# A change to a kernel

A Trainium2 kernel in raw Bass. Each change is traced through the code before it is run; then its result is given, and at the end why.

## The inputs

From the reference program:

~~~python
kernel_name = 'mk_decoder_preln_d2_seqx_r8_778fd9'
~~~

The reference program's inputs, by name, type and shape:

~~~text
x: float32 [128, 64, 128]
ctx_1024: float32 [128, 64, 128]
mask_Bx1xS2_bk0: bool [128, 1, 64]
L0_attn_wq: float32 [128, 128]
L0_attn_bq: float32 [128]
L0_attn_wk: float32 [64, 128]
L0_attn_bk: float32 [64]
L0_attn_wv: float32 [64, 128]
L0_attn_bv: float32 [64]
L0_attn_wo: float32 [128, 128]
L0_attn_bo: float32 [128]
L0_attn_ln_g: float32 [128]
L0_attn_ln_b: float32 [128]
L0_xattn_Wq: float32 [128, 128]
L0_xattn_bq: float32 [128]
L0_xattn_Wk: float32 [128, 128]
L0_xattn_bk: float32 [128]
L0_xattn_Wv: float32 [128, 128]
L0_xattn_bv: float32 [128]
L0_xattn_We: float32 [128, 256]
L0_xattn_be: float32 [128]
L0_ffn_gamma: float32 [128]
L0_ffn_beta: float32 [128]
L0_ffn_w_q: float32 [2048, 128]
L0_ffn_keys: float32 [8, 32, 2, 128]
L0_ffn_key_in: float32 [1024, 128]
L0_ffn_key_out: float32 [1024, 128]
L1_attn_q_w: float32 [128, 128]
L1_attn_q_b: float32 [128]
L1_attn_k_w: float32 [128, 128]
L1_attn_k_b: float32 [128]
L1_attn_v_w: float32 [128, 128]
L1_attn_v_b: float32 [128]
L1_attn_o_w: float32 [128, 128]
L1_attn_o_b: float32 [128]
L1_xattn_W_out: float32 [128, 128]
L1_xattn_scale: float32 []
L1_xattn_log_C: float32 []
L1_ffn_router_w: float32 [128, 8]
L1_ffn_up_w: float32 [8, 128, 512]
L1_ffn_down_w: float32 [8, 512, 128]
~~~

## The kernel

This version passes the check below. Parts that the changes do not touch are left out, as marked.

~~~python
from contextlib import ExitStack
import numpy as np
import concourse.bass as bass
from concourse import mybir
P = 128
SEQ = 64
HEADS = 16
DH = P // HEADS
PAIRS = HEADS // 2
SETS = 2
PER_SET = HEADS // SETS
PARTS = 3
MASK_ROWS = SEQ + 2 * PARTS
EPS = 1e-5
# ... lines 15 to 22 left out
GROUP = 4
# ... lines 24 to 33 left out
X = mybir.AxisListType.X
# ... lines 35 to 41 left out
ROWS = ("bv0", "bo0", "g0", "b0", "bv1", "bo1")
# ... lines 43 to 45 left out
class Tile:
    def __init__(self, t, u, pair):
        self.t, self.u, self.pair = t, u, pair
    def now(self, base=0):
        return self.t + (base + 1)
    def before(self, n, base=0):
        return self.t + (base + 1 - n)
    def ahead(self, n, base, tiles):
        if isinstance(self.t, int):
            return min(self.t + n, tiles - 1) + base + 1
# ... lines 56 to 61 stand in the diff
    eng.wait_ge(sem, value)
def tile_col(block, T):
    return block.rearrange("p (t o) -> p t o", o=1)[:, T.t, :]
def staggered(nc, eng, tiles, segments, unrolled=0):
    lag = max(l for l, _ in segments)
    peel = max(lag + 2 + lag % 2, unrolled)
    for s in range(peel):
        for l, seg in segments:
            if s >= l:
                seg(Tile(s - l, (s - l) % 2, (s - l) // 2))
    with nc.Fori(peel // 2, tiles // 2, engines=[eng.engine]) as i:
        for u in range(2):
            for l, seg in segments:
                seg(Tile(2 * i + (u - l), (u - l) % 2, i + (u - l) // 2))
    for s in range(tiles, tiles + lag):
# ... lines 77 to 82 stand in the diff
    NG = NT // GROUP
    with ExitStack() as es:
        def sb(name, shape, dt=F32):
            return es.enter_context(nc.sbuf_tensor(name, shape, dt))
        def sem(name):
            return es.enter_context(nc.semaphore(name))
# ... lines 89 to 106 left out
        st_all = sb("st_all", [P, NT, 6])
        rs = sb("rstd", [P, NT])
        t64 = sb("t64", [P, 8, NT])
# ... lines 110 to 114 left out
        less_half = sb("less_half", [P, GROUP])
        moment = sb("moments", [P, 2, 3, GROUP])
        rs_bn, less_mean_bn = sb("rstd_bn", [P, NT]), sb("less_mean_bn", [P, NT])
# ... lines 118 to 122 left out
        def R(name):
            a = ROWS.index(name) * P
            return row[:, a:a + P]
# ... lines 126 to 132 left out
        big = work_space.enter_context(nc.sbuf_tensor("big", [P, 2 * MOE * HID], F32))
        work = work_space.enter_context(nc.sbuf_tensor("work", [P, WORK], F32))
        o_all = big[:, 0:NT * P].rearrange("p (t d) -> p t d", d=P)
# ... lines 136 to 181 left out
        def group_cols(block):
            return block.rearrange("p (g t) -> p g t", t=GROUP)
        top[0] = 0
        xng, aTg = group_buffer(), group_buffer()
# ... lines 186 to 300 left out
        gates_of = t64[:, 0:8, :].rearrange("p n t -> p (n t)")[:, 0:2 * QUAD * MOE].rearrange("p (u t n) -> p u t n", u=2, t=QUAD)
# ... lines 302 to 308 left out
        xs_g, o_g, xT_g, cT_g = by_group(xs), by_group(o_all), by_group(xTt), by_group(cTt)
        rs_g, mean_g = group_cols(rs[:, :]), group_cols(mv[:, 0, :])
# ... lines 311 to 316 left out
        x_stats, moment_step, moment_seen, moments_ready = sem("x_stats"), sem("moment_step"), sem("moment_seen"), sem("moments_ready")
# ... lines 318 to 320 left out
        phase = sem("phase_ready")
# ... lines 322 to 324 left out
        qb_ready, kc_ready, kx_ready, vb_ready = sem("qb_ready"), sem("kc_ready"), sem("kx_ready"), sem("vb_ready")
        s_done, mx_ready, less_max, probs_ready = sem("scores_done"), sem("max_ready"), sem("less_max"), sem("probs_ready")
        turned, turned_ready = sem("probsT_done"), sem("probsT_ready")
        sT_done, tanh_done, pv_done = sem("scoresT_done"), sem("tanh_done"), sem("pv_done")
        pre_ready, res_ready = sem("less_mean_ready"), sem("residual_ready")
# ... lines 330 to 339 stand in the diff
            sem("xscores_done"), sem("xmax_ready"), sem("xnegmax_ready"), sem("xprobs_ready"), sem("xprobsT_raw"),
            sem("xprobsT_ready"), sem("xout_done"), sem("rden_ready"), sem("xrec_ready"))
        bn_done = sem("bn_done")
        xb_ready, sim_done, v8_ready, d_ready, ex_ready = (
# ... lines 344 to 362 left out
        PHASE = dict(attn0=1, norm0=2, out0=3, cross0=4, memory=5, attn1=6, cross1=7, routing=8, experts=9)
        NORM = dict(attn0=0, out0=NT, cross0=NT + NG, attn1=NT + 2 * NG, cross1=2 * NT + 2 * NG, routing=3 * NT + 2 * NG)
        ATTN = dict(attn0=0, attn1=NT, cross1=2 * NT)
        OUTT = dict(attn1=0, cross1=NT)
        PROJ = dict(out0=0, attn1=NG, cross1=NG + NT)
# ... lines 368 to 372 left out
        def _(sp):
# ... lines 374 to 394 left out
            sp.wait_ge(phase, PHASE["norm0"])
# ... lines 396 to 399 left out
            sp.wait_ge(phase, PHASE["attn1"])
            sp.dma_start(up_w, up.rearrange("e p h -> p e h")).then_inc(experts_in, 16)
            sp.dma_start(down_w, down.rearrange("e (c p) d -> p e c d", p=P)).then_inc(experts_in, 16)
            sp.wait_ge(phase, PHASE["cross1"])
# ... lines 404 to 415 left out
            def spread_gates(T):
                sp.wait_ge(rows_out, T.step(16, 16))
                for e in range(MOE):
                    need(sp, prod_ready, T.step(MOE, e + 1 - SLOTS))
                    sp.dma_start(GB[:, e % SLOTS, :], gate_rows[T.t, e].unsqueeze(0).to_broadcast([P, WIDE])).then_inc(gb_in[e % SLOTS], 16)
# ... lines 421 to 426 left out
        def _(pool):
            pool.memset(less_half[:, :], -0.5)
# ... lines 429 to 435 left out
            pool.tensor_tensor(part_rows, ident[:, 0:PARTS], ident[:, SEQ:SEQ + PARTS], ALU.add)
            pool.tensor_copy(bias_parts[:, 0], R("bv0")).then_inc(bias_step, 1)
            pool.wait_ge(bias_step, 1)
            pool.tensor_tensor(bias_rest[:, 0], R("bv0"), bias_parts[:, 0], ALU.subtract).then_inc(bias_step, 1)
# ... lines 440 to 442 left out
            pool.tensor_tensor(bias_rest[:, 1], bias_rest[:, 0], bias_parts[:, 1], ALU.subtract).then_inc(bias_step, 1)
            pool.wait_ge(bias_step, 4)
            for n, part in enumerate((bias_parts[:, 0], bias_parts[:, 1], bias_rest[:, 1])):
                to = bias_rest[:, 2] if n == 2 else bias_rest[:, 0] if n == 0 else bias_b[:, :]
                ins = pool.tensor_tensor(to, part, part_rows[:, n:n + 1].to_broadcast([P, P]), ALU.mult)
            ins.then_inc(bias_step, 1)
            pool.wait_ge(bias_step, 5)
            pool.tensor_tensor(bias_rest[:, 0], bias_rest[:, 0], bias_rest[:, 2], ALU.add).then_inc(bias_step, 1)
            pool.wait_ge(bias_step, 6)
            pool.tensor_tensor(bias_b[:, :], bias_b[:, :], bias_rest[:, 0], ALU.add).then_inc(bias_ready, 1)
            own_head = C("own_head").unsqueeze(1).unsqueeze(3).to_broadcast([P, 2, PER_SET, SEQ])
            def spread(base):
                def seg(T):
                    u = T.u
                    pool.wait_ge(kc_ready, T.now(base))
                    need(pool, s_done, T.before(2, base))
                    pool.tensor_tensor(KX[:, u].rearrange("p b (h k) -> p b h k", h=PER_SET),
                                       KC[:, u].unsqueeze(2).to_broadcast([P, 2, PER_SET, SEQ]), own_head, ALU.mult)\
                        .then_inc(kx_ready, 1)
                return seg
# ... lines 463 to 473 stand in the diff
                total, apart, square = [moment[:, u, n, :] for n in range(3)]
                def after(n):
                    pool.wait_ge(moment_step, T.step(STAGES, n))
                    pool.sem_inc(moment_seen, 1)
                pool.wait_ge(x_stats, T.now())
                need(pool, bn_xn, T.before(2))
                pool.tensor_tensor(total, st[:, :, 1], st[:, :, 4], ALU.add)
                pool.tensor_tensor(apart, st[:, :, 1], st[:, :, 4], ALU.subtract)
                pool.tensor_tensor(square, st[:, :, 2], st[:, :, 5], ALU.add).then_inc(moment_step, 1)
# ... lines 483 to 485 left out
                pool.tensor_scalar(square, square, 1.0 / P, EPS, ALU.mult, ALU.add).then_inc(moment_step, 1)
# ... lines 487 to 489 left out
                pool.tensor_tensor(square, square, apart, ALU.add).then_inc(moment_step, 1)
                after(4)
                pool.tensor_tensor(rs_of[:, T.t], square, less_half[:, :], ALU.pow).then_inc(moment_step, 1)
                after(5)
                pool.tensor_tensor(less_mean_of[:, T.t], total, rs_of[:, T.t], ALU.mult).then_inc(moment_step, 1)
                after(6)
                pool.sem_inc(moments_ready, 1)
            pool.wait_ge(ones_ready, 1)
            staggered(nc, pool, NG, [(0, moments)])
            pool.wait_ge(phase, PHASE["memory"])
            def candidates(T):
# ... lines 501 to 504 left out
                pool.tensor_tensor(CD[:, :, 0:TOP2 * TOPK].rearrange("p h (i j) -> p h i j", i=TOP2),
                                   x[:, :, 0:TOP2].unsqueeze(3).to_broadcast([P, PH, TOP2, TOPK]),
                                   y.unsqueeze(2).to_broadcast([P, PH, TOP2, TOPK]), ALU.mult)
                pool.tensor_tensor(CD[:, :, TOP2 * TOPK:].rearrange("p h (i j) -> p h i j", i=DEEP),
                                   x[:, :, TOP2:].unsqueeze(3).to_broadcast([P, PH, DEEP, TOP2]),
                                   y[:, :, 0:TOP2].unsqueeze(2).to_broadcast([P, PH, DEEP, TOP2]), ALU.mult).then_inc(cand_ready, 1)
            def terms(T):
# ... lines 512 to 517 left out
                pool.tensor_tensor(IN2, keys_of(u), second, ALU.subtract).then_inc(less_second, 1)
                pool.tensor_tensor(wide, y, second[:, 0], ALU.mult)
                pool.wait_ge(less_second, T.now())
                pool.sem_inc(rank_seen, 1)
                pool.tensor_scalar(IN2, IN2, 0.0, None, ALU.is_ge).then_inc(in2_ready, 1)
                pool.wait_ge(in2_ready, T.now())
                pool.sem_inc(rank_seen, 1)
                pool.tensor_scalar(rest, IN2[:, 0], -1.0, 1.0, ALU.mult, ALU.add).then_inc(far_ready, 1)
# ... lines 526 to 529 left out
            def second_one_hot(T):
                pool.wait_ge(far_ready, T.now())
                pool.wait_ge(top_ready, T.now())
                pool.tensor_tensor(IN2, IN2, hots[:, :, T.u], ALU.subtract).then_inc(hot_ready, 1)
            staggered(nc, pool, NT, [(0, candidates), (1, second_one_hot), (0, terms)])
            pool.wait_ge(phase, PHASE["attn1"])
            staggered(nc, pool, NT, [(0, spread(ATTN["attn1"]))])
            pool.wait_ge(phase, PHASE["cross1"])
            def ctx_values(T):
                u = T.u
                pool.wait_ge(ctx_in[u], T.pair * 16 + 16)
                need(pool, pv_done, T.before(2, ATTN["cross1"]))
                need(pool, w_split, T.before(LATER + 1))
                pool.sem_inc(ctx_seen, 1)
# ... lines 544 to 555 left out
            def lower_weights(T):
                if isinstance(T.t, int) and T.t == 0:
                    pool.wait_ge(w_step, 1)
                pool.wait_ge(vb_ready, T.ahead(LATER, ATTN["cross1"], NT))
                pool.sem_inc(ctx_seen, 1)
                pool.tensor_tensor(w_low_parts[:, T.t], up_parts[:, T.t], w_up_parts[:, T.t], ALU.subtract)
                pool.tensor_tensor(d_low_parts[:, T.t], down_parts[:, T.t], d_up_parts[:, T.t], ALU.subtract).then_inc(w_split, 1)
            staggered(nc, pool, NT, [(0, ctx_values), (LATER, lower_weights)])
        @block.scalar
        def _(act):
# ... lines 566 to 574 left out
            def deviations(n, width=NT):
                act.wait_ge(var_ready, n)
                act.activation(t64[:, 1, 0:width], t64[:, 0, 0:width], ACT.Sqrt).then_inc(std_ready, 1)
            def copy_aT(base, projected, projected_base):
                def seg(T):
                    act.wait_ge(aT_raw, T.now(base))
                    need(act, projected, T.before(2, projected_base))
                    act.activation(aT[:, T.u, :], psA, ACT.Copy).then_inc(aT_ready, 1)
                return seg
            def exps(base):
                def seg(T):
                    act.wait_ge(less_max, T.step(SETS, SETS, base))
                    act.activation(PQ[:, T.u, :], PQ[:, T.u, :], ACT.Exp).then_inc(probs_ready, 1)
                return seg
            def copy_probsT(base, half):
                def seg(T):
                    act.wait_ge(turned, T.step(2, half + 1, base))
                    if half == 0:
                        need(act, pv_done, T.before(2, base))
                    act.activation(PT[:, T.u, half * 512:half * 512 + 512], psPT[:, half, :], ACT.Copy).then_inc(turned_ready, 1)
                return seg
            def copy_k(name):
                base = ATTN[name]
                def seg(T):
                    act.wait_ge(k_done, T.now(base))
                    need(act, kx_ready, T.before(2, base))
                    act.activation(KC[:, T.u].rearrange("p b k -> p (b k)"), psK[name], ACT.Identity, bias=bk_s[:, 0:1]).then_inc(kc_ready, 1)
                return seg
            def copy_q(name):
                base = ATTN[name]
                def seg(T):
                    act.wait_ge(q_done, T.now(base))
                    need(act, s_done, T.before(2, base))
                    act.activation(QT[:, T.u, :], psQ[name], ACT.Identity, bias=bq_s[:, 0:1]).then_inc(qb_ready, 1)
                return seg
            def copy_v(base):
                def seg(T):
                    act.wait_ge(v_done, T.now(base))
                    need(act, pv_done, T.before(2, base))
                    for h in range(2):
                        part = slice(SEQ * h, SEQ * h + SEQ)
                        ins = act.activation(VBp[part, T.u, :, :, h, 0:DH], psV[part, :].rearrange("p (b i d) -> p b i d", b=2, i=PAIRS), ACT.Copy)
                    ins.then_inc(vb_ready, 1)
                return seg
            def turned_output(T):
                act.wait_ge(oT_done, T.now(OUTT["attn1"]))
                need(act, y_done, T.before(2, PROJ["attn1"]))
                act.activation(OT[:, T.u, :], psOT1, ACT.Identity, bias=sc[:, 30:31]).then_inc(oT_ready, 1)
            def scaled_rows(T):
                need(act, aT_raw, T.before(2, NORM["attn0"]))
                act.activation(xn[:, T.u, :], xs[:, T.t, :], ACT.Identity, scale=tile_col(s_in[:, 0, :], T), bias=tile_col(less_mean_q[:, :], T))\
                    .then_inc(pre_ready, 1)
            def copy_oT(base):
                def seg(T):
                    act.wait_ge(oT_done, T.now(base))
# ... lines 630 to 656 stand in the diff
                need(act, e_done, T.before(2))
                act.activation(aTg[:, T.u], psAx, ACT.Copy).then_inc(aT_ready, 1)
            def entangle(T):
                u = T.u
                act.wait_ge(e_done, T.now())
                need(act, xs_done, T.before(2))
                act.activation(ent[:, u], psE, ACT.Tanh, bias=sc[:, 12:13]).then_inc(e_ready, 1)
                act.wait_ge(vT_done, T.now())
                need(act, v_raw, T.before(2))
                act.activation(VT[:, u], psVT, ACT.Identity, bias=K("xbv")).then_inc(vT_ready, 1)
            def x_exps(T):
# ... lines 668 to 674 left out
                for b in range(2):
                    part = slice(SEQ * b, SEQ * b + SEQ)
                    ins = act.activation(PB[part, u, :, part], SX[part, u], ACT.Exp, scale=XSCALE)
# ... lines 678 to 682 left out
            def normed_rows(T):
                act.wait_ge(moments_ready, T.now())
                need(act, bn_raw, T.before(2))
                for t in range(GROUP):
                    ins = act.activation(yg[:, T.u, t, :], xs_g[:, T.t, t, :], ACT.Identity, scale=group_cols(rs_bn[:, :])[:, T.t, t:t + 1],
                                         bias=group_cols(less_mean_bn[:, :])[:, T.t, t:t + 1])
                ins.then_inc(bn_xn, 1)
            def keep_xT(T):
                act.wait_ge(bn_raw, T.now())
                act.activation(xT_g[:, T.t], psBN, ACT.Copy).then_inc(bn_ready, 1)
            staggered(nc, act, NG, [(1, copy_xnT), (3, copy_pT), (2, x_exps), (1, entangle), (6, keep_xT), (5, normed_rows)])
            act.wait_ge(xo_done, NG)
# ... lines 695 to 701 stand in the diff
                act.activation(xb[:, T.u, :], xTt[:, T.t, :], ACT.Identity, scale=sc[:, 13:14], bias=sc[:, 14:15])\
                    .then_inc(xb_ready, 1)
            def key_exps(T):
                need(act, xy_ready, T.before(2))
                act.wait_ge(d_ready, T.now())
                act.wait_ge(best_less_ready, T.now())
                act.activation(EX[:, T.u, 0:BEST + 2 * NS], DIFF[:, T.u], ACT.Exp).then_inc(ex_ready, 1)
            def best_one_hot(T):
                act.wait_ge(d_ready, T.now())
                need(act, scaled_ready, T.before(2))
                act.activation(hots[:, :, T.u], keys_diff(T.u), ACT.Relu, scale=FAR, bias=1.0).then_inc(top_ready, 1)
            def scaled_one_hots(T):
# ... lines 714 to 717 left out
                for h in range(PH):
                    ins = act.activation(one_hot_sides[:, :, :, h, :], one_hots_of(u)[:, :, :, h, :], ACT.Copy, scale=RZ[:, u, h:h + 1])
                ins.then_inc(scaled_ready, 1)
            def below_least(T):
# ... lines 722 to 725 left out
                for h in range(PH):
                    ins = act.activation(psLESS[:, :, h, :], terms_of(u)[:, :, h, :], ACT.Identity, scale=-1.0, bias=T8[:, u, h, TOPK - 1:TOPK])
                ins.then_inc(share_ready, 1)
            def hidden(T):
                need(act, hg_ready, T.before(2))
# ... lines 731 to 742 stand in the diff
            for e in range(0, MOE, 2):
                ins = act.activation(d_up[:, e:e + 2].rearrange("p e c d -> p (e c d)"),
                                     down_w[:, e:e + 2].rearrange("p e c d -> p (e c d)"), ACT.Copy)
            ins.then_inc(w_step, 1)
            act.wait_ge(phase, PHASE["cross1"])
            b2 = ATTN["cross1"]
            def tanhs(T):
                act.wait_ge(sT_done, T.now())
                need(act, pv_done, T.before(2, b2))
                act.activation(PT[:, T.u, :], psST, ACT.Tanh, scale=sc[:, 3:4]).then_inc(tanh_done, 1)
            def bounded_exps(T):
                act.wait_ge(tanh_done, T.now())
# ... lines 755 to 761 stand in the diff
                act.activation(cT_g[:, g], bank, ACT.Copy).then_inc(aT_ready, 1)
            def share_exps(n, tiles):
                act.wait_ge(lg_less_max, n)
                act.activation(le[:, tiles], le[:, tiles], ACT.Exp).then_inc(le_ready, 1)
            for g in range(AHEAD):
                keep_aT(g, psAg[g % 2])
            share_exps(1, slice(0, AHEAD * GROUP))
            def gelu(T, k):
                n = k % RING
                act.wait_ge(up_done, T.step(STEPS, k + 1))
                need(act, h_split, T.step(STEPS, k + 1 - RING))
                act.activation(hid[n], psU[n], ACT.Gelu_apprx_tanh).then_inc(hid_ready, 1)
            def upper_half(T, k):
                n = k % RING
                act.wait_ge(hid_ready, T.step(STEPS, k + 1))
                need(act, down_done, T.step(STEPS, k + 1 - RING))
                act.activation(h_up[:, n], hid[n], ACT.Copy).then_inc(h_up_ready, 1)
            def of(step, k):
                return lambda T: step(T, k)
            def between(T):
                for k in range(1, STEPS):
# ... lines 783 to 787 left out
                    if last_routed(T, k - 1):
                        share_exps(2, slice(AHEAD * GROUP, NT))
            staggered(nc, act, NT // QUAD, [(0, of(gelu, 0)), (0, of(upper_half, 0)), (0, between)], unrolled=BESIDE + 1)
        @block.tensor
        def _(pe):
# ... lines 793 to 804 left out
                def seg(T):
                    pe.wait_ge(xn_ready, T.now(base))
                    need(pe, aT_ready, T.before(len(banks), base))
                    for t in range(GROUP):
                        ins = pe.transpose(banks[T.u % len(banks)][:, t, :], xng[:, T.u, t, :], ident)
                    ins.then_inc(aT_raw, 1)
# ... lines 811 to 813 left out
                def seg(T):
                    pe.wait_ge(xn_ready, T.now(nbase))
                    need(pe, aT_ready, T.before(1, nbase))
                    if name == "attn1":
                        need(pe, qb_ready, T.before(1, base))
                    pe.transpose(psA, xn[:, T.u, :], ident).then_inc(aT_raw, 1)
# ... lines 820 to 822 left out
                def seg(T):
                    pe.wait_ge(aT_ready, T.now(nbase))
                    need(pe, kc_ready, T.before(1, base))
                    if name == "attn0":
                        need(pe, qb_ready, T.before(1, base))
                    else:
                        need(pe, oT_ready, T.before(5, OUTT["attn1"]))
                    pe.matmul(psK[name], w, aT[:, T.u, :], start=True, stop=True).then_inc(k_done, 1)
# ... lines 831 to 833 left out
                def seg(T):
                    pe.wait_ge(aT_ready, T.now(nbase))
                    need(pe, qb_ready, T.before(1, base))
                    if name == "attn0":
                        pe.wait_ge(kc_ready, T.now(base))
                    pe.matmul(psQ[name], w, aT[:, T.u, :], start=True, stop=True).then_inc(q_done, 1)
                return seg
            def project_v(name, nbase, w, bias):
                base = ATTN[name]
                def seg(T):
# ... lines 844 to 847 left out
                    pe.sem_inc(pe_seen, 1)
# ... lines 849 to 859 left out
            def scores(base, causal):
                def seg(T):
# ... lines 862 to 865 left out
                    pe.sem_inc(pe_seen, 1)
# ... lines 867 to 875 left out
            def scoresT(base):
                def seg(T):
                    u = T.u
                    pe.wait_ge(keys_in[u], T.pair * 16 + 16)
                    pe.wait_ge(aT_ready, T.now(NORM["cross1"]))
                    need(pe, tanh_done, T.before(1))
                    pe.sem_inc(pe_seen, 1)
                    for g in range(SETS):
                        for b in range(2):
                            rows, part = slice(SEQ * g, SEQ * g + SEQ), slice(SEQ * b, SEQ * b + SEQ)
                            ins = pe.matmul(psST[part, g, :].rearrange("p (j k) -> p j k", j=PER_SET), ctx_keys[rows, u, part],
                                            wide_queries[rows, u, :, part], start=True, stop=True)
                    ins.then_inc(sT_done, 1)
                return seg
            def probsT(base, half):
                def seg(T):
                    if half == 0:
                        pe.wait_ge(probs_ready, T.now(base))
                    need(pe, turned_ready, T.step(2, half - 1, base))
                    for n in range(PAIRS // 2):
                        i = half * (PAIRS // 2) + n
                        ins = pe.transpose(psPT[:, half, n * P:n * P + P], PQ[:, T.u, i * P:i * P + P], ident)
                    ins.then_inc(turned, 1)
                return seg
            def values_of_pairs(base):
                def seg(T):
                    u = T.u
                    pe.wait_ge(vb_ready, T.now(base))
                    need(pe, o_ready, T.before(1, base))
                    for i in range(PAIRS):
                        if i % (PAIRS // 2) == 0:
                            pe.wait_ge(turned_ready, T.step(2, i // (PAIRS // 2) + 1, base))
                        for b in range(2):
                            part = slice(SEQ * b, SEQ * b + SEQ)
                            a = i * P + SEQ * b
                            ins = pe.matmul(psOq[part, 2 * i:2 * i + 2, :].rearrange("p h d -> p (h d)"), PT[:, u, a:a + SEQ],
                                            VBp[:, u, b, i].rearrange("p h d -> p (h d)"), start=True, stop=True)
                    ins.then_inc(pv_done, 1)
                return seg
            def values_of_heads(base):
                def seg(T):
                    u = T.u
                    pe.wait_ge(probs_ready, T.now(base))
                    pe.wait_ge(vb_ready, T.now(base))
                    need(pe, o_ready, T.before(1, base))
                    for h in range(HEADS):
                        side = slice(SEQ * (h % 2), SEQ * (h % 2) + SEQ)
                        ins = pe.matmul(psOh[side, h // 2].rearrange("p b d -> p (b d)"), PT[:, u, h * SEQ:h * SEQ + SEQ],
                                        VBh[:, u, h].rearrange("p b d -> p (b d)"), start=True, stop=True)
                    ins.then_inc(pv_done, 1)
                return seg
            def outputT(base, nbase):
                def seg(T):
                    pe.wait_ge(o_ready, T.now(base))
                    if base == ATTN["cross1"]:
                        need(pe, oT_ready, T.before(1, OUTT["cross1"]))
                        pe.sem_inc(pe_seen, 1)
# ... lines 933 to 944 left out
                def seg(T):
                    pe.wait_ge(ready, T.now(rbase))
                    need(pe, y_used, T.before(1, base))
                    if shared is not None:
                        sem, n, sbase = shared
                        pe.wait_ge(sem, T.ahead(n, sbase, NT))
                    to = psXY if base == PROJ["cross1"] else psY
                    pe.matmul(to, src(T.u), w, start=True, stop=True).then_inc(y_done, 1)
                return seg
            b0 = ATTN["attn0"]
            pe.wait_ge(phase, PHASE["attn0"])
# ... lines 956 to 960 left out
            pe.wait_ge(phase, PHASE["out0"])
# ... lines 962 to 968 left out
            pe.wait_ge(phase, PHASE["cross0"])
            pe.wait_ge(ctx_loaded, 16)
            def entangled(T):
# ... lines 972 to 974 left out
                pe.matmul(psE, small[:, A1, :], aTg[:, T.u], start=False, stop=True).then_inc(e_done, 1)
# ... lines 976 to 1012 left out
            pe.wait_ge(phase, PHASE["memory"])
# ... lines 1014 to 1025 left out
            def spread_heads(T):
# ... lines 1027 to 1029 left out
                pe.sem_inc(pe_seen, 1)
# ... lines 1031 to 1049 left out
            pe.wait_ge(phase, PHASE["attn1"])
# ... lines 1051 to 1057 left out
            pe.wait_ge(phase, PHASE["cross1"])
# ... lines 1059 to 1066 left out
            pe.wait_ge(phase, PHASE["routing"])
# ... lines 1068 to 1115 left out
            def down_project(T, k):
# ... lines 1117 to 1120 left out
                pe.wait_ge(h_split, T.step(STEPS, k + 1))
# ... lines 1122 to 1127 left out
            def back(T):
                pe.wait_ge(acc_done, T.step(MOE, MOE))
# ... lines 1130 to 1139 left out
                def seg(T):
                    for k in range(first, last):
                        up_project(T, k)
                        down_project(T, k - RING)
                        routed(T, k)
# ... lines 1145 to 1156 left out
        def _(dve):
            seen = [0]
            def rsqrt(dst, src, width=NT):
                seen[0] += 1
                dve.tensor_scalar(t64[:, 0, 0:width], src, EPS, None, ALU.add).then_inc(var_ready, 1)
                dve.wait_ge(std_ready, seen[0])
                dve.reciprocal(dst, t64[:, 1, 0:width])
                dve.drain()
# ... lines 1165 to 1185 left out
            dve.sem_inc(quantised, 1)
# ... lines 1187 to 1239 left out
            mean, var = mv[:, 0, :], mv[:, 1, :]
# ... lines 1241 to 1267 left out
            dve.sem_inc(phase, 1)
            def quantised_rows(T):
                u = T.u
                dve.wait_ge(pre_ready, T.now())
                dve.sem_inc(x_seen, 1)
                dve.tensor_scalar(xn[:, u, :], xn[:, u, :], MAGIC, -MAGIC, ALU.add, ALU.add).then_inc(xn_step, 1)
                dve.wait_ge(xn_step, T.now())
                dve.tensor_tensor(xn[:, u, :], xn[:, u, :], tile_col(s_in[:, 1, :], T).to_broadcast([P, P]), ALU.mult).then_inc(xn_ready, 1)
            def normed_groups(base):
                def seg(T):
                    need(dve, aT_raw, T.before(2, base))
                    for t in range(GROUP):
                        ins = dve.tensor_scalar(xng[:, T.u, t, :], xs_g[:, T.t, t, :], mean_g[:, T.t, t:t + 1], rs_g[:, T.t, t:t + 1],
                                                ALU.subtract, ALU.mult)
                    ins.then_inc(xn_ready, 1)
                return seg
            def normed_rows(base):
                def seg(T):
                    need(dve, aT_raw, T.before(2, base))
                    dve.tensor_scalar(xn[:, T.u, :], xs[:, T.t, :], tile_col(mv[:, 0, :], T), tile_col(rs[:, :], T), ALU.subtract, ALU.mult)\
                        .then_inc(xn_ready, 1)
                return seg
            def normed_beside_spread(base):
                def seg(T):
                    need(dve, aT_raw, T.before(2, base))
                    dve.scalar_tensor_tensor(out=xn[:, T.u, :], in0=xs[:, T.t, :], scalar=tile_col(mv[:, 0, :], T),
                                             in1=tile_col(rs[:, :], T).to_broadcast([P, P]), op0=ALU.subtract, op1=ALU.mult)\
                        .then_inc(xn_ready, 1)
# ... lines 1296 to 1300 left out
                def seg(T):
                    dve.wait_ge(s_done, T.now(base))
                    dve.tensor_reduce(mx[:, T.u, g * PER_SET:g * PER_SET + PER_SET], psS[:, g * PER_SET:g * PER_SET + PER_SET, :], X, ALU.max)\
                        .then_inc(mx_ready, 1)
                return seg
            def less_maxima(base, g):
                def seg(T):
                    heads = slice(g * PER_SET, g * PER_SET + PER_SET)
                    dve.wait_ge(mx_ready, T.step(SETS, g + 1, base))
                    need(dve, turned, T.step(2, -2, base))
                    dve.tensor_tensor(set_of(PQ, T.u, g), psS[:, heads, :],
                                      mx[:, T.u, heads].unsqueeze(2).to_broadcast([P, PER_SET, SEQ]), ALU.subtract).then_inc(less_max, 1)
                return seg
            def head_sums(base):
                def seg(T):
                    need(dve, o_ready, T.before(2, base))
                    dve.wait_ge(pv_done, T.now(base))
                    dve.reciprocal(rec[:, T.u, 0:HEADS], psOq[:, :, DH]).then_inc(rec_ready, 1)
                return seg
            def normalised(base, obase):
                def seg(T):
                    u = T.u
                    dve.wait_ge(rec_ready, T.now(base))
                    if obase is not None:
                        need(dve, oT_done, T.before(2, obase))
                    to = o_all[:, T.t, :] if obase is None else O[:, u, 0]
                    dve.tensor_tensor(to.rearrange("p (h d) -> p h d", h=HEADS), psOq[:, :, 0:DH],
                                      rec[:, u, 0:HEADS].unsqueeze(2).to_broadcast([P, HEADS, DH]), ALU.mult).then_inc(o_ready, 1)
                return seg
            st_g = by_group(st_all[:, :, :])
            def stats_of_new(T):
                dve.drain()
                dve.bn_stats(st_all[:, T.t, :], xs[:, T.t, :])
            def add_output(T):
                dve.wait_ge(y_done, T.now(PROJ["cross1"]))
                dve.tensor_tensor(xs[:, T.t, :], psXY, xs[:, T.t, :], ALU.add).then_inc(y_used, 1)
            def biased_output(T):
                need(dve, res_ready, T.before(2))
                dve.wait_ge(y_done, T.now(PROJ["attn1"]))
                dve.tensor_tensor(ytmp[:, T.u, :], psY, R("bo1"), ALU.add).then_inc(y_used, 1)
            def add_biased(T):
                dve.wait_ge(y_used, T.now(PROJ["attn1"]))
                dve.tensor_tensor(xs[:, T.t, :], xs[:, T.t, :], ytmp[:, T.u, :], ALU.add).then_inc(res_ready, 1)
            def stats_of_biased(T):
                dve.wait_ge(res_ready, T.now())
                dve.sem_inc(x_seen, 1)
                dve.bn_stats(st_all[:, T.t, :], xs[:, T.t, :])
# ... lines 1348 to 1382 stand in the diff
                u = T.u
                need(dve, aT_raw, T.before(2, NORM["out0"]))
                for t in range(GROUP):
                    ins = dve.tensor_scalar(xng[:, u, t, :], o_g[:, T.t, t, :], quant_g[:, T.t, t:t + 1], MAGIC, ALU.mult, ALU.add)
                ins.then_inc(xn_ready, 1)
            def scaled_projection(T):
                dve.wait_ge(y_done, T.now(PROJ["out0"]))
                for t in range(GROUP):
                    ins = dve.scalar_tensor_tensor(out=xs_g[:, T.t, t, :], in0=psYg[T.u][:, t, :], scalar=back_g[:, T.t, t:t + 1],
                                                   in1=xs_g[:, T.t, t, :], op0=ALU.mult, op1=ALU.add)
                ins.then_inc(y_used, 1)
            def stats_of_added(T):
                dve.wait_ge(y_used, T.now(PROJ["out0"]))
                dve.sem_inc(x_seen, 1)
                for t in range(GROUP):
                    dve.bn_stats(st_g[:, T.t, t, :], xs_g[:, T.t, t, :])
            dve.wait_ge(x_biased, NT)
            staggered(nc, dve, NG, [(0, quantised_output), (2, scaled_projection), (3, stats_of_added)])
            row_moments()
            rsqrt(rs[:, :], var)
            dve.memset(PB[:, :, :], 0.0)
            dve.drain()
            dve.sem_inc(phase, 1)
            def x_maxima(T):
                u = T.u
                dve.wait_ge(xs_done, T.now())
                dve.tensor_reduce(xden[:, 0, u, :], psSx, X, ALU.max).then_inc(xmx_ready, 1)
                dve.wait_ge(xmx_ready, T.now())
                need(dve, p_ready, T.before(2))
                dve.tensor_tensor(SX[:, u], psSx, xden[:, 0, u, :].unsqueeze(2).to_broadcast([P, GROUP, SEQ]), ALU.subtract)\
                    .then_inc(nmx_ready, 1)
            def x_sums(T):
                u = T.u
                dve.wait_ge(p_ready, T.now())
                dve.tensor_reduce(xden[:, 1, u, :], PB[:, u], X, ALU.add).then_inc(rden_ready, 1)
# ... lines 1418 to 1431 left out
            def feature_stats(T):
                dve.wait_ge(bn_ready, T.now())
                dve.sem_inc(xT_seen, 1)
                dve.bn_stats(bnst[:, T.t, :], xT_g[:, T.t].rearrange("p t d -> p (t d)")).then_inc(bn_done, 1)
            staggered(nc, dve, NG, [(2, x_maxima), (7, feature_stats), (3, x_sums), (4, add_cross), (0, normed_groups(NORM["cross0"]))])
            dve.wait_ge(bn_done, NG)
# ... lines 1438 to 1446 left out
            dve.sem_inc(phase, 1)
            sim = psSim.rearrange("p (n k) -> p n k", k=NKEY)
            def top_keys(T):
                need(dve, best_less_ready, T.before(2))
                dve.wait_ge(sim_done, T.now())
                dve.sem_inc(sim_seen, 1)
# ... lines 1453 to 1455 left out
            def less_best(T):
# ... lines 1457 to 1460 left out
                dve.tensor_tensor(keys_diff(u), sim.rearrange("p (s h) k -> p s h k", s=2), top.to_broadcast([P, 2, PH, NKEY]),
                                  ALU.subtract).then_inc(d_ready, 1)
# ... lines 1463 to 1469 left out
            def top_pairs(T):
                need(dve, share_ready, T.before(2))
                dve.wait_ge(cand_ready, T.now())
                dve.sem_inc(cand_seen, 1)
# ... lines 1474 to 1476 left out
            def pair_sums(T):
                need(dve, rz_ready, T.before(2))
                dve.wait_ge(t8_ready, T.now())
                dve.tensor_reduce(Z[:, T.u, :], T8[:, T.u], X, ALU.add).then_inc(z_ready, 1)
# ... lines 1481 to 1506 left out
            def add_memory(T):
                dve.wait_ge(m_done, T.now())
                dve.tensor_tensor(xs[:, T.t, :], psM, xs[:, T.t, :], ALU.add).then_inc(y_used_m, 1)
            def stats_with_memory(T):
                dve.wait_ge(y_used_m, T.now())
                dve.sem_inc(x_seen, 1)
# ... lines 1513 to 1520 left out
            dve.sem_inc(phase, 1)
# ... lines 1522 to 1529 left out
            dve.sem_inc(phase, 1)
# ... lines 1531 to 1537 left out
            def stats_of_sum(T):
                dve.wait_ge(y_used, T.now(PROJ["cross1"]))
                dve.sem_inc(x_seen, 1)
                dve.bn_stats(st_all[:, T.t, :], xs[:, T.t, :])
            def normalised_heads(T):
# ... lines 1543 to 1548 left out
                dve.tensor_tensor(O[:, u, 0].rearrange("p (b i d) -> p i b d", b=2, i=PAIRS), psOh[:, :, :, 0:DH],
                                  r.unsqueeze(3).to_broadcast([P, PAIRS, 2, DH]), ALU.mult).then_inc(o_ready, 1)
# ... lines 1551 to 1553 left out
            dve.sem_inc(phase, 1)
# ... lines 1555 to 1565 left out
            def less_largest(tiles):
                n = tiles.stop - tiles.start
                dve.drain()
                dve.tensor_tensor(le[:, tiles], lg[:, tiles], l8[:, tiles, 0:1].to_broadcast([P, n, MOE]), ALU.subtract).then_inc(lg_less_max, 1)
# ... lines 1570 to 1582 left out
            def halves(T):
# ... lines 1584 to 1588 left out
                dve.tensor_tensor(a_low[:, u, :], cT_quad[:, T.t, :], a_up[:, u, :].bitcast(F32), ALU.subtract).then_inc(a_split, 1)
# ... lines 1590 to 1614 left out
            def weighted(T, e):
                dve.wait_ge(down_done, T.step(STEPS, 2 * e + 2))
                need(dve, acc_done, T.step(MOE, e))
                dve.wait_ge(gb_in[e % SLOTS], T.step(16 * MOE // SLOTS, 16 * (e // SLOTS + 1)))
                dve.tensor_tensor(prod[:, :], psD[e % 2], GB[:, e % SLOTS], ALU.mult).then_inc(prod_ready, 1)
            def lower_half(T, k):
                n = k % RING
                dve.wait_ge(h_up_ready, T.step(STEPS, k + 1))
                need(dve, down_done, T.step(STEPS, k + 1 - RING))
                dve.tensor_tensor(h_low[:, n], hid[n], h_up[:, n].bitcast(F32), ALU.subtract).then_inc(h_split, 1)
            def added(T, e):
                dve.wait_ge(prod_ready, T.step(MOE, e + 1))
# ... lines 1627 to 1629 left out
                else:
                    dve.tensor_tensor(acc[:, T.u, :], acc[:, T.u, :], prod[:, :], ALU.add).then_inc(acc_done, 1)
# ... lines 1632 to 1649 left out
            def add_experts(T):
                dve.wait_ge(back_done, T.now())
                dve.tensor_tensor(xs_quad[:, T.t], xs_quad[:, T.t], psB, ALU.add).then_inc(out_ready, 1)
# ... lines 1653 to 1664 left out
    for _ in range(PARTS):
# ... lines 1666 to 1728 left out
~~~

## The check

Each version is built for the chip and then run in the instruction-level simulator with its race detector on. The run must end, and the outputs must be finite and agree with the reference within bounds. A version can fail by a data race, a semaphore race, a deadlock, NaN or inf, wrong values, a read of memory that it has not written, or a refusal by the build. The simulator fills memory that was never written with NaN and refuses most reads of bytes that still belong to an earlier tile.

## Change 1, to the kernel above

~~~diff
--- before.py
+++ after.py
@@ -56,6 +56,12 @@
         return self.t + (base + 1 + n)
     def step(self, per_tile, k, base=0):
         return self.t * per_tile + (base * per_tile + k)
+class Fourth(Tile):
+    def __init__(self, t, u, pair, place, group):
+        super().__init__(t, u, pair)
+        self.place, self.group = place, group
+    def gathered(self):
+        return Tile(self.group, None, None)
 def need(eng, sem, value):
     if isinstance(value, int) and value <= 0:
         return
@@ -77,6 +83,23 @@
         for l, seg in segments:
             if s - l < tiles:
                 seg(Tile(s - l, (s - l) % 2, (s - l) // 2))
+def staggered_by_four(nc, eng, tiles, segments):
+    lag = max(l for l, _ in segments)
+    peel = (lag + 2 + 3) // 4 * 4
+    def fixed(t):
+        return Fourth(t, t % 2, t // 2, t % 4, t // 4)
+    for s in range(peel):
+        for l, seg in segments:
+            if s >= l:
+                seg(fixed(s - l))
+    with nc.Fori(peel // 4, tiles // 4, engines=[eng.engine]) as i:
+        for v in range(4):
+            for l, seg in segments:
+                seg(Fourth(4 * i + (v - l), (v - l) % 2, 2 * i + (v - l) // 2, (v - l) % 4, i + (v - l) // 4))
+    for s in range(tiles, tiles + lag):
+        for l, seg in segments:
+            if s - l < tiles:
+                seg(fixed(s - l))
 def build(nc, x, ctxT, ctx, mask, consts, rows, cols, wq0, wk0, wv0, wo0, xWq, xWk, xWvT, xWeT, wqk, keysT, key_inT,
           key_out, wq1, wk1, wv1, wo1, wout, scal, router, up, down, out):
     NT = x.shape[0] // P
@@ -330,10 +353,11 @@
         rec_ready, o_ready, oT_done, oT_ready = sem("rec_ready"), sem("o_ready"), sem("oT_done"), sem("oT_ready")
         y_done, y_used = sem("y_done"), sem("y_used")
         x_biased, x_seen = sem("x_biased"), sem("x_seen")
-        ln_step, ln_ready, squares_done = sem("ln_step"), sem("ln_ready"), sem("squares_done")
+        o_stats, o_moment_step, o_moments, o_whitened, o_gained, ln_ready = (
+            sem("o_stats"), sem("o_moment_step"), sem("o_moments"), sem("o_whitened"), sem("o_gained"), sem("ln_ready"))
         ctx_seen = sem("ctx_seen")
         bias_step, bias_ready = sem("bias_step"), sem("bias_ready")
-        o_seen, xT_seen, sim_seen, ln_seen, y_seen, pe_seen = sem("o_seen"), sem("xT_seen"), sem("sim_seen"), sem("ln_seen"), sem("y_seen"), sem("pe_seen")
+        o_seen, xT_seen, sim_seen, y_seen, pe_seen = sem("o_seen"), sem("xT_seen"), sem("sim_seen"), sem("y_seen"), sem("pe_seen")
         e_done, vT_done, e_ready, vT_ready, v_raw, v_ready = (
             sem("e_done"), sem("vT_done"), sem("e_ready"), sem("vT_ready"), sem("v_raw"), sem("v_ready"))
         xs_done, xmx_ready, nmx_ready, p_ready, pT_raw, pT_ready, xo_done, rden_ready, xrec_ready = (
@@ -463,11 +487,61 @@
             def add_output_bias(T):
                 pool.wait_ge(xn_ready, T.now(NORM["attn0"]))
                 pool.tensor_tensor(xs[:, T.t, :], xs[:, T.t, :], R("bo0"), ALU.add).then_inc(x_biased, 1)
-            pool.wait_ge(phase, PHASE["attn0"])
-            staggered(nc, pool, NT, [(0, spread(ATTN["attn0"])), (0, add_output_bias)])
             stats_by_group = by_group(st_all[:, :, :])
             rs_of, less_mean_of = group_cols(rs_bn[:, :]), group_cols(less_mean_bn[:, :])
             STAGES = 6
+            total_o, apart_o, square_o = [moment[:, 0, n, :] for n in range(3)]
+            def output_squares(T):
+                if T.place != GROUP - 1:
+                    return
+                G = T.gathered()
+                st = stats_by_group[:, G.t]
+                pool.wait_ge(o_stats, T.now())
+                pool.sem_inc(moment_seen, 1)
+                pool.tensor_tensor(total_o, st[:, :, 1], st[:, :, 4], ALU.add)
+                pool.tensor_tensor(apart_o, st[:, :, 1], st[:, :, 4], ALU.subtract)
+                pool.tensor_tensor(square_o, st[:, :, 2], st[:, :, 5], ALU.add).then_inc(o_moment_step, 1)
+                pool.wait_ge(o_moment_step, G.step(STAGES, 1))
+                pool.sem_inc(moment_seen, 1)
+                pool.tensor_tensor(apart_o, apart_o, apart_o, ALU.mult)
+                pool.tensor_scalar(total_o, total_o, -0.5, None, ALU.mult)
+                pool.tensor_scalar(square_o, square_o, 1.0 / P, EPS, ALU.mult, ALU.add).then_inc(o_moment_step, 1)
+                pool.wait_ge(o_moment_step, G.step(STAGES, 2))
+                pool.sem_inc(moment_seen, 1)
+                pool.tensor_scalar(apart_o, apart_o, 0.25, None, ALU.mult).then_inc(o_moment_step, 1)
+                pool.wait_ge(o_moment_step, G.step(STAGES, 3))
+                pool.sem_inc(moment_seen, 1)
+                pool.tensor_tensor(square_o, square_o, apart_o, ALU.add).then_inc(o_moment_step, 1)
+            def output_moments(T):
+                if T.place != GROUP - 1:
+                    return
+                G = T.gathered()
+                pool.wait_ge(o_moment_step, G.step(STAGES, 4))
+                pool.sem_inc(moment_seen, 1)
+                pool.tensor_tensor(rs_of[:, G.t], square_o, less_half[:, :], ALU.pow).then_inc(o_moment_step, 1)
+                pool.wait_ge(o_moment_step, G.step(STAGES, 5))
+                pool.sem_inc(moment_seen, 1)
+                pool.tensor_tensor(less_mean_of[:, G.t], total_o, rs_of[:, G.t], ALU.mult).then_inc(o_moment_step, 1)
+                pool.wait_ge(o_moment_step, G.step(STAGES, 6))
+                pool.sem_inc(o_moments, GROUP)
+            def output_gain(T):
+                if T.place != GROUP - 1:
+                    return
+                o = o_g[:, T.group]
+                pool.wait_ge(o_whitened, T.now())
+                pool.sem_inc(moment_seen, 1)
+                pool.tensor_tensor(o, o, R("g0").unsqueeze(1).to_broadcast([P, GROUP, P]), ALU.mult).then_inc(o_gained, 1)
+            def output_shift(T):
+                if T.place != GROUP - 1:
+                    return
+                G = T.gathered()
+                o = o_g[:, G.t]
+                pool.wait_ge(o_gained, G.now())
+                pool.sem_inc(moment_seen, 1)
+                pool.tensor_tensor(o, o, R("b0").unsqueeze(1).to_broadcast([P, GROUP, P]), ALU.add).then_inc(ln_ready, GROUP)
+            pool.wait_ge(phase, PHASE["attn0"])
+            staggered_by_four(nc, pool, NT, [(0, spread(ATTN["attn0"])), (0, add_output_bias), (6, output_squares), (7, output_moments),
+                                             (12, output_gain), (13, output_shift)])
             def moments(T):
                 u = T.u
                 st = stats_by_group[:, T.t]
@@ -630,27 +704,24 @@
                     need(act, y_done, T.before(2, PROJ["cross1"]))
                     act.activation(OT[:, T.u, :], psOT, ACT.Copy).then_inc(oT_ready, 1)
                 return seg
+            def whitened_output(T):
+                act.wait_ge(o_moments, T.now())
+                act.activation(o_all[:, T.t, :], o_all[:, T.t, :], ACT.Identity, scale=tile_col(rs_bn[:, :], T), bias=tile_col(less_mean_bn[:, :], T))\
+                    .then_inc(o_whitened, 1)
             deviations(1)
             deviations(2)
             act.wait_ge(phase, PHASE["attn0"])
             b0 = ATTN["attn0"]
             staggered(nc, act, NT, [(6, copy_probsT(b0, 1)), (5, exps(b0)), (2, copy_aT(NORM["attn0"], v_done, b0)), (0, scaled_rows),
-                                    (3, copy_q("attn0")), (4, copy_v(b0)), (2, copy_k("attn0")), (5, copy_probsT(b0, 0))])
+                                    (3, copy_q("attn0")), (4, copy_v(b0)), (2, copy_k("attn0")), (5, copy_probsT(b0, 0)),
+                                    (11, whitened_output)])
             deviations(3)
-            def squares(T):
-                act.wait_ge(ln_ready, T.now())
-                need(act, squares_done, T.step(GROUP, -GROUP))
-                for t in range(GROUP):
-                    act.activation(aTg[:, T.u, t, :], o_g[:, T.t, t, :], ACT.Square, accum_out=group_cols(t64[:, 2, :])[:, T.t, t:t + 1])\
-                        .then_inc(squares_done, 1)
-            staggered(nc, act, NG, [(0, squares)])
-            deviations(4)
             def copy_ints(T):
                 act.wait_ge(aT_raw, T.now(NORM["out0"]))
                 need(act, y_done, T.before(2, PROJ["out0"]))
                 act.activation(ints[:, T.u], psAg[T.u], ACT.Identity, bias=sc[:, 25:26]).then_inc(aT_ready, 1)
             staggered(nc, act, NG, [(1, copy_ints)])
-            deviations(5)
+            deviations(4)
             act.wait_ge(phase, PHASE["cross0"])
             def copy_xnT(T):
                 act.wait_ge(aT_raw, T.now(NORM["cross0"]))
@@ -695,7 +766,7 @@
             act.wait_ge(rden_ready, NG)
             act.wait_ge(tables, 16 * (1 + P // NKEY))
             act.activation(KI.rearrange("p (j i) -> p i j", j=NKEY), kin.rearrange("p (i j) -> p i j", j=NKEY), ACT.Copy).then_inc(keys_turned, 1)
-            deviations(6, 1)
+            deviations(5, 1)
             act.wait_ge(phase, PHASE["memory"])
             def normed(T):
                 need(act, sim_done, T.before(2))
@@ -731,12 +802,12 @@
                 act.wait_ge(h_done, T.now())
                 act.activation(HT[:, T.u], psH, ACT.Gelu).then_inc(h_ready, 1)
             staggered(nc, act, NT, [(0, normed), (2, key_exps), (5, hidden), (2, best_one_hot), (3, below_least), (3, scaled_one_hots)])
-            deviations(7)
+            deviations(6)
             act.wait_ge(phase, PHASE["attn1"])
             b1 = ATTN["attn1"]
             staggered(nc, act, NT, [(3, copy_probsT(b1, 1)), (0, copy_aT(NORM["attn1"], v_done, b1)), (5, turned_output), (2, exps(b1)),
                                     (0, copy_k("attn1")), (0, copy_q("attn1")), (1, copy_v(b1)), (2, copy_probsT(b1, 0))])
-            deviations(8)
+            deviations(7)
             act.wait_ge(experts_in, 32)
             for e in range(0, MOE, 2):
                 act.activation(w_up[:, e:e + 2].rearrange("p e h -> p (e h)"), up_w[:, e:e + 2].rearrange("p e h -> p (e h)"), ACT.Copy)
@@ -755,7 +826,7 @@
                 act.activation(PT[:, T.u, :], PT[:, T.u, :], ACT.Exp, scale=sc[:, 2:3], bias=tile_col(mbias[:, :], T))\
                     .then_inc(probs_ready, 1)
             staggered(nc, act, NT, [(2, tanhs), (4, copy_oT(OUTT["cross1"])), (2, bounded_exps)])
-            deviations(9)
+            deviations(8)
             act.wait_ge(phase, PHASE["routing"])
             def keep_aT(g, bank):
                 act.wait_ge(aT_raw, NORM["routing"] + g + 1)
@@ -1348,35 +1419,23 @@
             def output_stats(T):
                 dve.wait_ge(o_ready, T.now())
                 dve.sem_inc(o_seen, 1)
+                dve.bn_stats(st_all[:, T.t, :], o_all[:, T.t, :]).then_inc(o_stats, 1)
+            def output_extent(T):
+                dve.wait_ge(ln_ready, T.now())
+                dve.sem_inc(o_seen, 1)
+                dve.tensor_reduce(tile_col(t64[:, 3, :], T), o_all[:, T.t, :], X, ALU.max, apply_absolute_value=True)
                 dve.bn_stats(st_all[:, T.t, :], o_all[:, T.t, :])
             b0 = ATTN["attn0"]
             staggered(nc, dve, NT, [(3, maxima(b0, 0)), (3, maxima(b0, 1)), (3, less_maxima(b0, 0)), (5, head_sums(b0)), (3, less_maxima(b0, 1)),
-                                    (0, quantised_rows), (5, normalised(b0, None)), (5, output_stats)])
+                                    (0, quantised_rows), (5, normalised(b0, None)), (5, output_stats), (17, output_extent)])
             row_moments()
-            rsqrt(rs[:, :], var)
-            dve.sem_inc(phase, 1)
-            def less_mean(T):
-                for t in range(GROUP):
-                    o = o_g[:, T.t, t, :]
-                    ins = dve.scalar_tensor_tensor(out=o, in0=o, scalar=mean_g[:, T.t, t:t + 1], in1=R("g0"), op0=ALU.subtract, op1=ALU.mult)
-                ins.then_inc(ln_step, 1)
-            def output_norm(T):
-                dve.wait_ge(ln_step, T.now())
-                dve.sem_inc(ln_seen, 1)
-                for t in range(GROUP):
-                    o = o_g[:, T.t, t, :]
-                    ins = dve.scalar_tensor_tensor(out=o, in0=o, scalar=rs_g[:, T.t, t:t + 1], in1=R("b0"), op0=ALU.mult, op1=ALU.add)
-                ins.then_inc(ln_ready, 1)
-            def output_max(T):
-                dve.wait_ge(ln_ready, T.now())
-                dve.tensor_reduce(group_cols(t64[:, 3, :])[:, T.t], o_g[:, T.t], X, ALU.max, apply_absolute_value=True)
-            staggered(nc, dve, NG, [(0, less_mean), (1, output_norm), (2, output_max)])
-            dve.wait_ge(squares_done, NT)
+            dve.tensor_tensor(t64[:, 5, :], mean, mean, ALU.mult)
             dve.drain()
-            dve.tensor_scalar(t64[:, 5, :], t64[:, 2, :], 1.0 / P, None, ALU.mult)
+            dve.tensor_tensor(t64[:, 5, :], t64[:, 5, :], var, ALU.add)
             dve.drain()
             rsqrt(t64[:, 6, :], t64[:, 5, :])
             quant_factors(t64[:, 3, :], t64[:, 6, :], sc[:, 19:20])
+            dve.sem_inc(phase, 1)
             dve.sem_inc(phase, 1)
             quant_g, back_g = group_cols(s_in[:, 0, :]), group_cols(s_in[:, 1, :])
             def quantised_output(T):
~~~

### Trace

1. Hunks in order.
   - `Fourth` and `staggered_by_four`: a four-way unrolled loop whose tiles carry `place` and `group`.
   - Semaphores: `ln_step`, `squares_done` and `ln_seen` go. `o_stats`, `o_moment_step`, `o_moments`, `o_whitened` and `o_gained` come.
   - Pool, attn0: `output_squares`, `output_moments`, `output_gain` and `output_shift` at lags 6, 7, 12 and 13. They touch `st_all`, `moment[:, 0]`, `rs_bn`, `less_mean_bn` and `o_all`.
   - Act, attn0: `whitened_output` at lag 11, in place on `o_all`. The `squares` loop is removed and the `deviations` numbers drop by one.
   - DVE: `output_stats` now increments `o_stats`; `output_extent` at lag 17 writes `t64[:, 3]` and `st_all`. The three-stage norm loop is removed, the mean square comes from moments, and `phase` is incremented twice together.

2. Loop helper. Pool lag is 13, so `peel = (13 + 2 + 3) // 4 * 4` = 16, and the dynamic loop starts at i = 4. At i = 4, v = 0, l = 13: tile 3, u = (-13) % 2 = 1, pair 8 - 7 = 1, place (-13) % 4 = 3, group 4 - 4 = 0. At v = 3, l = 0: tile 19, place 3, group 4. `place` is a Python integer, so `if T.place != GROUP - 1` resolves at build time. The drain handles tiles NT-13 to NT-1 for the deepest segment. The indices are right.

3. Arithmetic. `total_o` becomes -(m1+m4)/2, the negated mean. `square_o` becomes (M1+M2)/P + EPS + (m1-m4)²/4. Power -0.5 gives rstd and their product gives -mean·rstd. Act forms o·rstd - mean·rstd, then Pool applies g0 and b0. This equals the old formula, and mean² + var equals the old mean square. No value fault shows here.

4. Is `less_half` complete before its first read, now ahead of `pool.wait_ge(ones_ready, 1)`? Its memset precedes the instruction that raises `bias_step` to 1, and Pool waits on that with `pool.wait_ge(bias_step, 1)`. Each core takes its share in order, and completion needs all eight cores, so this closes.

5. `o_all` handovers for group 0: DVE `normalised` raises `o_ready`, and `output_stats` waits on it and raises `o_stats`. Pool waits `o_stats >= 4` and later raises `o_moments` by 4. Act writes and raises `o_whitened`; Pool waits 4, multiplies, raises `o_gained`, waits 1, adds, and raises `ln_ready` by 4. DVE waits `ln_ready`. Every data handover is ordered, provided the queues can advance.

6. Can the queues advance? The position of each wait in its stream matters. Pool step s issues, in list order: `spread(s)`, `add_output_bias(s)`, `output_squares(s-6)`, `output_moments(s-7)`, `output_gain(s-12)`, `output_shift(s-13)`. Act step s issues `copy_probsT` half 1 (s-6), `exps(s-5)`, `copy_aT(s-2)`, `scaled_rows(s)`, `copy_q(s-3)`, `copy_v(s-4)`, `copy_k(s-2)`, `copy_probsT` half 0 (s-5), and last `whitened_output(s-11)`.

7. First gathered group. `output_squares` of tile 3 falls in Pool step 9. It needs `o_stats >= 4`, from DVE step 8, which is earlier. `output_moments` of tile 3 falls in Pool step 10. That is the first place where `pool.sem_inc(o_moments, GROUP)` is emitted, because tiles 0 to 2 return at once.

8. Pool step 10 begins with `spread` of tile 10: `pool.wait_ge(kc_ready, T.now(base))`, base 0, hence `kc_ready >= 11`. The printed source is Act's `copy_k`, `.then_inc(kc_ready, 1)`, one per tile, at lag 2. The eleventh increment is `copy_k` of tile 10, in Act step 12.

9. Act must finish step 11 first. Its last segment is `whitened_output` of tile 0: `act.wait_ge(o_moments, T.now())`, hence `o_moments >= 1`. By then `copy_k` has served tiles 0 to 9, so `kc_ready` is at most 10. Act's peel is 11 + 2 + 1 = 14, so step 11 is emitted statically with exactly this order.

10. Could Pool pass the waiting `spread(10)` and run `output_moments` first? Both stand in one Pool stream, and the wait precedes the later instructions. The Trainium skill's PSUM page describes the ScalarE, VectorE and GpSimdE queues as strict FIFO. Act likewise cannot bring `copy_k(10)` ahead of its wait. Pool needs `kc_ready = 11`, behind Act's wait for `o_moments >= 1`; Act needs `o_moments`, behind Pool's wait. The cycle is closed.

11. Does the cycle depend on timing or on NT? It occurs at fixed tiles 0 and 10, before any dynamic loop. For every group g for which tile 4g+10 exists it has the same form: `whitened_output(4g)` in Act step 4g+11 needs Pool step 4g+10, whose first wait needs Act step 4g+12. Nothing else printed raises `o_moments`.

12. Remaining places. Pool step 15 runs `output_gain` of tile 3, needing Act step 14, which adds no new cycle by itself. `output_extent(t)` at DVE step t+17 needs Pool step 4g+16 for group g; that step's `spread(4g+16)` needs `kc_ready` from Act step 4g+18, and so `aT_ready` and `xn_ready` of tile 4g+16, which DVE supplies in step 4g+16, before step 4g+17. That edge is free of a cycle.

13. `t64[:, 3]` is now filled before `row_moments()` runs. Whether that helper uses row 3 as scratch lies in omitted lines, so it stays undecided. The two `phase` increments raise it to 2 and then 3 from one engine; a later release of `norm0` is safe for the SP wait.

14. Weighing: the undecided scratch row would only matter after the attn0 loop ends. The cycle of steps 8 to 10 comes first and holds on every schedule. The run should stop with Pool waiting on `kc_ready >= 11` and Act on `o_moments >= 1`, the other engines then starving: a deadlock is forecast.

Verdict before the run: it deadlocks (chance of passing: 4 in 100).

### Result

The version deadlocked.

~~~text
DeadlockException: Deadlock detected!
simulate(): machine quiescent with 41 timeline(s) still parked — deadlock:
  core 0 I-10090: parked on SemWait { wait: SyncWait { sync_type: semaphore, id: 150, ant_name: Some("pv_done"), wait_mode: sem_ge_imm, wait_value: Some(7), wait_reg: None }, receive_overhead_ns: 7 }
  core 0 I-1512: parked on SemWait { wait: SyncWait { sync_type: semaphore, id: 163, ant_name: Some("o_moments"), wait_mode: sem_ge_imm, wait_value: Some(1), wait_reg: None }, receive_overhead_ns: 8 }
  core 0 I-3990: parked on SemWait { wait: SyncWait { sync_type: semaphore, id: 147, ant_name: Some("probsT_ready"), wait_mode: sem_ge_reg, wait_value: None, wait_reg: Some("PE_tmp_3987") }, receive_overhead_ns: 29 }
[cut]
~~~

## Trying a fix

Steps 8 to 10 found this: the cut message's `o_moments` line, value 1, is `whitened_output` of tile 0. A repair must put that wait after everything Pool's `spread(10)` needs: `kc_ready >= 11` (Act step 12) and `s_done >= 9` (before Act step 13's `exps`). Lag 13 does.

~~~diff
--- before.py
+++ after.py
@@ -715,5 +715,5 @@
             staggered(nc, act, NT, [(6, copy_probsT(b0, 1)), (5, exps(b0)), (2, copy_aT(NORM["attn0"], v_done, b0)), (0, scaled_rows),
                                     (3, copy_q("attn0")), (4, copy_v(b0)), (2, copy_k("attn0")), (5, copy_probsT(b0, 0)),
-                                    (11, whitened_output)])
+                                    (13, whitened_output)])
             deviations(3)
             def copy_ints(T):
~~~

At the end of Act step 4g+13 `copy_k` and `exps` have forced both counts that `spread(4g+10)` needs, so Pool reaches `output_moments`. `output_gain` in Pool step 4g+15 then needs Act step 4g+16, which needs no later Pool step, and DVE lag 17 still follows Pool step 4g+16. Act's peel becomes 16, even and no longer than Pool's. The main remaining risk is the left-out `row_moments`, which may overwrite `t64[:, 3]`, now filled before it runs. Chance of passing: 73 in 100.

The patched version passed the check.

The passing run confirms that lag 13 breaks the cycle, and that `output_extent` at lag 17 and `t64[:, 3]` hold; it was a simulator run, not one on a chip. The patch cures the fault and places `whitened_output` two steps later. "A repair must" overstates `s_done >= 9`: lag 12 already follows `copy_k` of tile 10, and whether it suffices rests on left-out PE order. It was not run. "Must" also leaves out a repair on Pool's side, which would emit the increment ahead of `spread(10)`; that was not run either. No other place needs mending.

## Why change 1 failed

The deciding rule is from the code: each stream meets its waits in written order, so a wait must not stand ahead of an instruction that its own increment depends on. The Trainium skill's PSUM page calls these engine queues strict FIFO. Before the change Act's attn0 list had no wait on a later Pool result, and the norm ran on DVE after the attn0 loop. A chip would hang likewise.

The trace in hindsight. The forecast was right. Steps 8 to 10 decided it. The printed part of the message shows Act's wait but not Pool's on `kc_ready`; the patched version's pass bears out the cycle. Step 12's "That edge is free of a cycle" followed only `xn_ready`, `aT_ready` and `kc_ready`; the PE order in attn0 is left out, so for lag 17 it was a partial argument. The patched version keeps 17 and ends, which bears it out. Step 13 left open whether `row_moments()` uses `t64[:, 3]` as scratch; the patched version keeps that placement and the two `phase` increments, so the simulator's values settle that doubt.

To carry over. When a stage fed by another engine's gathered result is added to a staggered list, compute the step in which the producer emits its increment, and check that every wait ahead of it there can be met by what stands before the consumer's own wait, in earlier steps or in the same one.
